# A change to a kernel

A Trainium2 kernel in raw Bass. Each change is traced through the code before it is run; then its result is given, and at the end why.

## The kernel

This version passes the check below. Parts that the changes do not touch are left out, as marked.

~~~python
from contextlib import ExitStack
import concourse.bass as bass
from concourse import mybir
F32 = mybir.dt.float32
BF16 = mybir.dt.bfloat16
I32 = mybir.dt.int32
ALU = mybir.AluOpType
ACT = mybir.ActivationFunctionType
AX = mybir.AxisListType
P = 128
D = 128
W = D + 1
EPS = 1e-5
BATCH = 7
SKIP = 1 << 17
DIGIT = 256
QUAD = 4
RING = 4
def graph_kernel(nc, x, src, dst, edge_weight, W_enc, b_enc, Wm1, bm1, Wm2, bm2, Wu, bu, gamma, beta,
                 W_out, b_out, W0, b0, W1, b1, fc0, bf0, fc1, bf1, out):
    N = x.shape[0]
    E = src.shape[0]
    T = -(-E // (P * 2 * BATCH)) * 2 * BATCH
    IT = T // (2 * BATCH)
    FULL = E // T
# ... lines 26 to 32 stand in the diff
    UNITS = -(-N // ROWS)
    LAST = N - ROWS
    assert T < DIGIT and N < DIGIT * DIGIT
    with ExitStack() as ctx:
        def sb(name, shape, dt=F32):
            return ctx.enter_context(nc.sbuf_tensor(name, shape, dt))
        def sem(name):
            return ctx.enter_context(nc.semaphore(name))
        def dram(name, shape):
            return nc.dram_tensor(name, shape, F32, kind="Internal").ap()
        msg_sum = dram("msg_sum", [TR, W])
        hop1 = dram("hop1", [TR, W])
        hop2 = dram("hop2", [TR, W])
# ... lines 46 to 51 left out
        before = sb("before", [P, P])
# ... lines 53 to 62 left out
        eps = sb("eps", [P, 1])
        zeros = sb("zeros", [P, ZROWS * W])
        nat = sb("nat", [P, 12, D])
        wT = sb("wT", [P, 9, D])
        gates = sb("gates", [P, 2, 64])
        cols = sb("cols", [P, 7])
        rows = sb("rows", [P, 7, D])
        bfs = sb("bfs", [P, 2])
# ... lines 71 to 75 left out
        raw = sb("raw", [P, 2, T], I32)
        raw_w = sb("raw_w", [P, T])
        edges = sb("edges", [P, T, 4])
# ... lines 79 to 83 left out
        class EdgeSet:
            def __init__(self, name):
                self.same = sb(f"{name}_same", [P, T])
                self.gat = sb(f"{name}_gat", [P, 2, T], I32)
                self.sca = sb(f"{name}_sca", [P, T], I32)
                self.hk = sb(f"{name}_hk", [P, 2])
                self.eq = sb(f"{name}_eq", [P, 4, P])
                self.widx = sb(f"{name}_widx", [P, 2], I32)
        by_dst_set = EdgeSet("dst")
        by_src_set = EdgeSet("src")
# ... lines 94 to 105 left out
        junk = sb("junk", [P, DIGIT])
# ... lines 107 to 111 left out
        st_gat = sb("st_gat", [P, 2, 2, BATCH], I32)
        st_sca = sb("st_sca", [P, 2, BATCH], I32)
        got = sb("got", [P, 2, 2, BATCH, W])
# ... lines 115 to 120 left out
        xin = sb("xin", [P, RING, QUAD, D])
        hin = sb("hin", [P, RING, QUAD, W])
        rin = sb("rin", [P, RING, QUAD, W])
# ... lines 124 to 139 stand in the diff
        s_load = sem("s_load")
        s_edge = sem("s_edge")
        s_fill = sem("s_fill")
        s_zero = sem("s_zero")
# ... lines 144 to 150 stand in the diff
        s_wm = sem("s_wm")
        s_wme = sem("s_wme")
        s_wdone = sem("s_wdone")
        s_dve = sem("s_dve")
        linked = [0]
        def link(dve, ins):
            linked[0] += 1
            ins.then_inc(s_dve, 1)
            dve.wait_ge(s_dve, linked[0])
        s_waited = sem("s_waited")
        def own_wait(eng):
            eng.sem_inc(s_waited, 1)
# ... lines 163 to 165 left out
        class SortPass:
            def __init__(self, name):
                self.hot1 = sem(f"{name}_hot1")
                self.used1 = sem(f"{name}_used1")
                self.total = sem(f"{name}_total")
                self.based = sem(f"{name}_based")
                self.hot2 = sem(f"{name}_hot2")
                self.prefix = sem(f"{name}_prefix")
                self.ranked = sem(f"{name}_ranked")
                self.used2 = sem(f"{name}_used2")
                self.placed = sem(f"{name}_placed")
                self.staged = sem(f"{name}_staged")
                self.sent = [sem(f"{name}_sent{h}") for h in range(2)]
                self.loaded = sem(f"{name}_loaded")
                self.chain = sem(f"{name}_chain")
# ... lines 181 to 191 left out
        def make_hot(dve, target, digit, t):
            for j in range(BATCH):
                ins = dve.tensor_scalar(target[:, j, :], digits_b[:, :], digit[:, bass.ds(t + j, 1)], None,
# ... lines 195 to 235 left out
        def ranks_vector(dve, ph, i, h, first, low):
# ... lines 237 to 249 left out
            if low:
                done = i * 8 + h * 4
# ... lines 252 to 279 left out
        def sort_pool(pool, ph, target):
            pool.wait_ge(ph.placed, 2 * IT)
            def batch(i, h, first):
                t = i * (2 * BATCH) + h * BATCH
                if not first:
                    pool.wait_ge(ph.sent[h], i * (16 * BATCH))
                    own_wait(pool)
                pool.tensor_copy(pos[:, h, :], positions[:, bass.ds(t, BATCH)]).then_inc(ph.staged, 1)
                pool.tensor_copy(load4[:, h, :, :], edges[:, bass.ds(t, BATCH), :]).then_inc(ph.staged, 1)
                pool.wait_ge(ph.staged, i * 4 + 2 * h + 2)
                own_wait(pool)
                for j in range(BATCH):
                    pool.indirect_dma_start(
                        target, bass.IndirectOffsetOnAxis(ap=pos[:, h, j:j + 1], axis=0), load4[:, h, j, :],
                        None, bounds_check=P * T - 1, oob_is_err=False).then_inc(ph.sent[h], 16)
# ... lines 295 to 298 left out
                batch(i, 1, False)
        def sort_load(sp, ph, target):
# ... lines 301 to 314 stand in the diff
            link(dve, dve.tensor_scalar(tmp2[:, :], keyf[:, :], -1.0, head_row[:, 0:1], ALU.mult, ALU.add))
            link(dve, dve.tensor_tensor(tmp1[:, :], tmp1[:, :], tmp2[:, :], ALU.mult))
            link(dve, dve.tensor_tensor(tmp2[:, :], keyf[:, :], tmp1[:, :], ALU.add))
            link(dve, dve.scalar_tensor_tensor(out=tmp2[:, 0:T - 1], in0=es.same[:, 1:T], scalar=float(SKIP),
                                               in1=tmp2[:, 0:T - 1], op0=ALU.mult, op1=ALU.add))
            link(dve, dve.tensor_copy(tmp2[:, T - 1:T], tail_row[:, :]))
            link(dve, dve.tensor_copy(es.sca[:, :], tmp2[:, :]))
            link(dve, dve.tensor_copy(es.hk[:, 0:1], keyf[:, 0:1]))
# ... lines 323 to 351 stand in the diff
                self.sorting = sorting
                name = f"e{turn}"
                self.turn, self.es, self.table, self.gathers, self.layer = turn, es, table, gathers, layer
                self.n = BATCH * len(gathers)
                self.staged = sem(f"{name}_staged")
                self.gat = [sem(f"{name}_gat{h}") for h in range(2)]
                self.used = sem(f"{name}_used")
                if layer is not None:
                    self.turned = sem(f"{name}_turned")
                    self.copied = sem(f"{name}_copied")
                    self.mixed = sem(f"{name}_mixed")
                    self.added = sem(f"{name}_added")
                self.messages = sem(f"{name}_messages")
                self.chain = sem(f"{name}_chain")
                self.summed = sem(f"{name}_summed")
                self.sent = [sem(f"{name}_sent{h}") for h in range(2)]
                self.parts, self.joined, self.joinedc, self.stored = s_parts, s_joined, s_joinedc, s_stored
        def edge_pool(pool, ph):
            es = ph.es
            def gather(i, h, first):
                pool.wait_ge(ph.staged, i * 2 + h + 1)
# ... lines 373 to 404 left out
        def edge_tensor(pe, ph):
            es = ph.es
# ... lines 407 to 440 left out
        def edge_scalar(act, ph):
            def batch(i, h, first):
                if ph.layer is not None:
                    for g in range(2):
# ... lines 445 to 447 left out
                        ins = act.activation(gT[:, g, :, :], turned[g], ACT.Copy).then_inc(ph.copied, 1)
                    act.wait_ge(ph.added, i * 2 + h + 1)
                    if not first:
                        act.wait_ge(ph.summed, i * 2 + h)
                    act.activation(msg[:, :, 0:D], pre[:, :, :], ACT.Relu).then_inc(ph.messages, 1)
                else:
                    act.wait_ge(ph.gat[h], i * (16 * ph.n) + 16 * ph.n)
                    if not first:
                        act.wait_ge(ph.summed, i * 2 + h)
                    for j in range(BATCH):
                        last = act.activation(msg[:, j, :], got[:, h, 0, j, :], ACT.Copy,
                                              scale=wcol[:, bass.ds(i * (2 * BATCH) + h * BATCH + j, 1)])
                    last.then_inc(ph.messages, 1)
            batch(0, 0, True)
            batch(0, 1, False)
# ... lines 463 to 474 stand in the diff
                    dve.wait_ge(ph.mixed, i * 2 + h + 1)
                    if not first:
                        dve.wait_ge(ph.messages, i * 2 + h)
                    dve.tensor_tensor(pre[:, :, :], mixed, ww[:, 7 * ph.layer + 2, :].unsqueeze(1)
                                      .to_broadcast([P, BATCH, D]), ALU.add).then_inc(ph.added, 1)
                dve.wait_ge(ph.messages, i * 2 + h + 1)
                dve.wait_ge(ph.gat[h], i * (16 * ph.n) + 16 * ph.n)
# ... lines 482 to 487 left out
                for j in range(BATCH):
                    last = run[:, 1 - h, BATCH - 1, :] if j == 0 else run[:, h, j - 1, :]
                    ins = dve.scalar_tensor_tensor(out=run[:, h, j, :], in0=last,
                                                   scalar=es.same[:, bass.ds(t + j, 1)], in1=msg[:, j, :],
                                                   op0=ALU.mult, op1=ALU.add)
                    ins.then_inc(ph.chain, 1)
                    dve.wait_ge(ph.chain, i * (2 * BATCH) + h * BATCH + j + 1)
                dve.sem_inc(ph.summed, 1)
                if ph.sorting is not None:
                    ranks_vector(dve, ph.sorting, i, h, i is 0, ph.layer == 0)
            link(dve, dve.memset(run[:, 1, BATCH - 1, :], 0.0))
            if ph.layer is not None:
# ... lines 500 to 507 stand in the diff
                batch(i, 0, False, True)
                batch(i, 1, False, True)
            batch(IT - 1, 0, False, False)
            batch(IT - 1, 1, False, False)
            dve.wait_ge(ph.joined, ph.turn + 1)
            dve.tensor_copy(merged[:, :, :], ps[:, 6, :].rearrange("p (b n) -> p b n", b=2)[:, :, 0:W])\
               .then_inc(ph.joinedc, 1)
        def edge_sync(sp, ph):
# ... lines 516 to 519 left out
            sp.wait_ge(ph.stored, 32 * (ph.turn + 1))
        class Unit:
            def __init__(self, i, c):
                self.round = i + c // RING
                self.slot = c % RING
                self.par = c % 2
                self.u = self.round * RING + self.slot
                self.looped = not isinstance(i, int)
                self.base = LAST if not self.looped and self.u == UNITS - 1 else self.u * ROWS
            def after(self, n):
                return self.looped or self.u >= n
        def in_step(eng, stages):
            depth = max(offset for offset, _ in stages)
            first = -(-depth // RING) + 1
            rounds = UNITS // RING
            def straight(steps):
                for s in steps:
                    for offset, stage in stages:
                        if 0 <= s - offset < UNITS:
                            stage(Unit(0, s - offset))
            straight(range(first * RING))
            with eng.Fori(first, rounds) as i:
                for k in range(RING):
                    for offset, stage in stages:
                        stage(Unit(i, k - offset))
            straight(range(rounds * RING, UNITS + depth))
        s_ab = [sem(f"s_ab{r}") for r in range(RING)]
        s_x = [sem(f"s_x{r}") for r in range(RING)]
        s_res = [sem(f"s_res{r}") for r in range(RING)]
        USES = [len(range(r, UNITS, RING)) for r in range(RING)]
        class DensePhase:
            def __init__(self, turn, a, b, target, layer, late_x, gated):
                name = f"d{turn}"
                self.a, self.b, self.target, self.layer, self.late_x = a, b, target, layer, late_x
                self.gated = gated
                self.turn = turn
                self.ab_before = 32 * (turn - 1)
                self.x_before = 16 * max(0, turn - 2)
                self.turned = sem(f"{name}_turned")
                self.copied = sem(f"{name}_copied")
                self.mixed = sem(f"{name}_mixed")
                if not gated:
                    self.stats = sem(f"{name}_stats")
# ... lines 563 to 569 stand in the diff
                    self.std2 = sem(f"{name}_std2")
                    self.recip2 = sem(f"{name}_recip2")
                    self.added = sem(f"{name}_added")
                if turn == 2:
                    self.turned2 = sem(f"{name}_turned2")
                    self.copied2 = sem(f"{name}_copied2")
# ... lines 576 to 588 stand in the diff
            def x_ready(self, t):
                return (t.round + 1) * 16 + self.x_before * USES[t.slot]
            def res_stored(self, t):
                return t.round * 16 + 16 * (self.turn - 1) * USES[t.slot]
        d1 = DensePhase(1, (x, xin, D), (msg_sum, rin, W), n1_table, 0, False, False)
        d2 = DensePhase(2, (n1_table, hin, D), (msg_sum, rin, W), x1_table, 1, (x, xin), False)
        d3 = DensePhase(3, (hop1, hin, W), (hop2, rin, W), out, None, (x1_table, xin), True)
        def node_rows(tab, base, c):
            return tab[bass.ds(base, ROWS), 0:c].rearrange("(p j) c -> p j c", j=QUAD)
        def dense_sync(sp, ph):
            def load(t):
                if t.after(RING):
                    sp.wait_ge(ph.turned, t.u * 2 - (RING - 1) * 2)
                    if ph.gated:
                        own_wait(sp)
                        sp.wait_ge(ph.degrees, t.u - (RING - 1))
                own_wait(sp)
                for tab, tile, c in (ph.a, ph.b):
                    sp.dma_start(tile[:, t.slot, :, 0:c], node_rows(tab, t.base, c)).then_inc(s_ab[t.slot], 16)
            def load_x(t):
                if t.after(RING):
                    sp.wait_ge(ph.added, t.u - (RING - 1))
                own_wait(sp)
                tab, tile = ph.late_x
                sp.dma_start(tile[:, t.slot, :, :], node_rows(tab, t.base, D)).then_inc(s_x[t.slot], 16)
            def store(t):
                sp.wait_ge(ph.done, t.u + 1)
                if not t.looped and t.u == UNITS - 1:
                    r = (UNITS - 2) % RING
                    sp.wait_ge(s_res[r], 16 * ph.turn * USES[r])
                own_wait(sp)
                sp.dma_start(node_rows(ph.target, t.base, D), res[:, t.slot, :, :]).then_inc(s_res[t.slot], 16)
            if ph.turn == 1:
                in_step(sp, [(0, load), (7, store)])
# ... lines 623 to 629 stand in the diff
            return ps[:, bank, :].rearrange("p (j e) -> p j e", j=QUAD)
        def turn_quad(pe, bank, tile):
# ... lines 632 to 637 stand in the diff
                if t.after(1):
                    pe.wait_ge(ph.copied, t.u * (2 if ph.gated else 3))
                turn_quad(pe, 0, ph.a[1][:, t.slot]).then_inc(ph.turned, 1)
                last = turn_quad(pe, 1, ph.b[1][:, t.slot])
                if not ph.gated:
                    last = pe.transpose(ps[0:QUAD, 2, 0:P], rin[:, t.slot, :, D], ident[:, :])
# ... lines 644 to 652 stand in the diff
                    pe.matmul(acc[:, j * P:(j + 1) * P], aT[:, t.par, 1, j, :], ww[:, 7 * ph.layer + 5, :],
                              start=False, stop=False, skip_group_check=True)
                pe.matmul(acc, cntT[0:5, t.par, :], bias5[:, ph.layer, :, :], start=False, stop=True,
                          skip_group_check=True).then_inc(ph.mixed, 1)
# ... lines 657 to 667 stand in the diff
                if t.after(1):
                    pe.wait_ge(ph.copied2, t.u)
                turn_quad(pe, 5, n2[:, t.par]).then_inc(ph.turned2, 1)
            def products2(t):
                pe.wait_ge(ph.copied2, t.u + 1)
                if t.after(2):
                    pe.wait_ge(ph.added, t.u - 1)
                acc = ps[:, 6 + t.par, :]
# ... lines 676 to 688 left out
        def dense_scalar(act, ph):
            def copies(t):
                for g in range(2):
# ... lines 692 to 694 left out
                    act.activation(aT[:, t.par, g, :, :], quad(g), ACT.Copy).then_inc(ph.copied, 1)
                if not ph.gated:
# ... lines 697 to 829 stand in the diff
        e2 = EdgePhase(2, by_src_set, hop1, [(x1_table, 1, D)], None, None)
        e3 = EdgePhase(3, by_src_set, hop2, [(hop1, 1, W)], None, None)
# ... lines 832 to 837 stand in the diff
                         (nat[:, 1:5, :].rearrange("p (l a) k -> p l (a k)", l=2), Wm1.rearrange("l o k -> o l k")),
# ... lines 839 to 852 left out
                         (rows[:, 6, 64:D], flat(fc1.rearrange("a b -> (a b)"), 64)),
                         (bfs[:, 0:1], flat(bf0, 1)), (bfs[:, 1:2], flat(bf1, 1))):
# ... lines 855 to 869 stand in the diff
            sort_load(sp, low_pass, by_low)
# ... lines 871 to 879 left out
        def _(pool):
# ... lines 881 to 897 left out
            pool.wait_ge(s_zero2, 16 * 2 * ZDMAS)
# ... lines 899 to 904 stand in the diff
            act.activation(wT[:, :, :], ps[:, 0:3, :].rearrange("p b n -> p (b n)")[:, 0:9 * D]
# ... lines 906 to 917 left out
        def _(pe):
# ... lines 919 to 930 left out
            for l in range(2):
                front = nat[:, 0, :] if l == 0 else scaleL[:, 0, :]
                shift = colsB[:, l, :]
# ... lines 934 to 940 left out
                product(7 * l + 6, [(colsB[:, 3 + l, :], ua)])
# ... lines 942 to 948 stand in the diff
            pe.wait_ge(high_pass.used1, 2 * IT)
            pe.sem_inc(high_pass.total, 1)
            dense_tensor(pe, d1)
# ... lines 952 to 967 stand in the diff
            dve.wait_ge(s_const, 5)
# ... lines 969 to 981 left out
            for l in range(2):
                last = dve.tensor_tensor(resid[:, l, :], ident[:, :], wT[:, 4 + 2 * l, :], ALU.add)
# ... lines 984 to 987 left out
            for l in range(2):
                link(dve, dve.tensor_tensor(bias5[:, l, :, :], ident[0:5, 0:QUAD].unsqueeze(2)
                                            .to_broadcast([5, QUAD, D]),
                                            ww[0:5, 7 * l + 6, :].unsqueeze(1).to_broadcast([5, QUAD, D]), ALU.mult))
# ... lines 992 to 1012 stand in the diff
            bases_vector(dve, low_pass, counts)
            edge_vector(dve, e0)
# ... lines 1015 to 1020 left out
            dve.wait_ge(high_pass.loaded, 16)
# ... lines 1022 to 1028 stand in the diff
_INS = ["x", "src", "dst", "edge_weight", "L0_gnn_W_enc", "L0_gnn_b_enc", "L0_gnn_Wm1", "L0_gnn_bm1",
        "L0_gnn_Wm2", "L0_gnn_bm2", "L0_gnn_Wu", "L0_gnn_bu", "L0_gnn_gamma", "L0_gnn_beta", "L0_gnn_W_out",
# ... lines 1031 to 1049 left out
    got = tuple(r.results[0][f"out_{i}_dram"] for i in range(len(_OUTS)))
    return got[0]
~~~

## The check

Each version is built for the chip and then run in the instruction-level simulator with its race detector on. The run must end, and the outputs must be finite and agree with the reference within bounds. A version can fail by a data race, a semaphore race, a deadlock, NaN or inf, wrong values, a read of memory that it has not written, or a refusal by the build. The simulator fills memory that was never written with NaN and refuses most reads of bytes that still belong to an earlier tile.

## Change 1, to the kernel above

~~~diff
--- before.py
+++ after.py
@@ -26,7 +26,7 @@
     REST = E - FULL * T
     HEAD = N + 1
     TAIL = HEAD + P
-    ZROWS = 33
+    ZROWS = 16
     TR = -(-(TAIL + P) // (P * ZROWS)) * P * ZROWS
     ZDMAS = TR // (P * ZROWS)
     ROWS = QUAD * P
@@ -124,16 +124,19 @@
         res = sb("res", [P, RING, QUAD, D])
         aT = sb("aT", [P, 2, 2, QUAD, P])
         cntT = sb("cntT", [5, 2, P])
-        stats = sb("stats", [P, 2, 2, QUAD, 6])
-        mv = sb("mv", [P, 2, 2, QUAD, 2])
-        sd = sb("sd", [P, 2, 2, QUAD])
-        rstd = sb("rstd", [P, 2, 2, QUAD])
+        stats = sb("stats", [P, 2, RING, QUAD, 6])
+        mv = sb("mv", [P, 2, RING, QUAD, 2])
+        sd = sb("sd", [P, 2, RING, QUAD])
+        rstd = sb("rstd", [P, 2, RING, QUAD])
+        shift = sb("shift", [P, RING, QUAD])
         n2 = sb("n2", [P, 2, QUAD, D])
         n2T = sb("n2T", [P, 2, QUAD, P])
-        vout = sb("vout", [P, 2, QUAD, D])
+        vout = sb("vout", [P, RING, QUAD, D])
         dg = sb("dg", [P, RING, 4, QUAD, 2])
-        yy = sb("yy", [P, 2, 3, QUAD, D])
-        tt = sb("tt", [P, 2, 3, QUAD, 2])
+        yy = sb("yy", [P, RING, 2, QUAD, D])
+        tt = sb("tt", [P, RING, 3, QUAD, 2])
+        wfc = sb("wfc", [P, 2])
+        cfc = sb("cfc", [P, 2])
         b3f = sb("b3f", [1, 3, D])
         b3b = sb("b3b", [1, 3, QUAD, D], BF16)
         ps = ctx.enter_context(nc.psum_tensor("ps", [P, 8, 512], F32))
@@ -144,7 +147,6 @@
         s_zero2 = sem("s_zero2")
         s_c0 = sem("s_c0")
         s_const = sem("s_const")
-        s_constd = sem("s_constd")
         s_wt = sem("s_wt")
         s_wte = sem("s_wte")
         s_wd = sem("s_wd")
@@ -301,14 +303,9 @@
             for h in range(2):
                 sp.wait_ge(ph.sent[h], 16 * BATCH * IT)
             sp.dma_start(edges[:, :, :], target.rearrange("(p t) c -> p t c", t=T)).then_inc(ph.loaded, 16)
-        class SetPrep:
-            def __init__(self, name):
-                self.diag = sem(f"{name}_diag")
-                self.keys = sem(f"{name}_keys")
-                self.masked = sem(f"{name}_masked")
-                self.count = sem(f"{name}_count")
-        dst_prep, src_prep = SetPrep("dprep"), SetPrep("sprep")
-        def prep_vector(dve, es, ph):
+        prep_diag, prep_keys, prep_masked, prep_count = (sem("prep_diag"), sem("prep_keys"), sem("prep_masked"),
+                                                         sem("prep_count"))
+        def prep_vector(dve, es, turn):
             link(dve, dve.memset(es.same[:, 0:1], 0.0))
             link(dve, dve.tensor_tensor(es.same[:, 1:T], keyf[:, 0:T - 1], keyf[:, 1:T], ALU.is_equal))
             link(dve, dve.tensor_scalar(tmp1[:, :], keyf[:, :], keyf[:, 0:1], None, ALU.is_equal))
@@ -323,29 +320,29 @@
             link(dve, dve.tensor_copy(es.hk[:, 1:2], keyf[:, T - 1:T]))
             for b in range(2):
                 dve.tensor_scalar(merge_d[:, b, :], ident[:, :], es.hk[:, b:b + 1], None,
-                                  ALU.mult).then_inc(ph.diag, 1)
-            dve.wait_ge(ph.keys, 1)
+                                  ALU.mult).then_inc(prep_diag, 1)
+            dve.wait_ge(prep_keys, turn + 1)
             for a in range(2):
                 for b in range(2):
                     link(dve, dve.tensor_scalar(es.eq[:, 2 * a + b, :], ps[:, 6, b * P:(b + 1) * P],
                                                 es.hk[:, a:a + 1], None, ALU.is_equal))
                     earlier = upto if (a, b) == (0, 1) else before
                     dve.tensor_tensor(merge_f[:, 2 * a + b, :], es.eq[:, 2 * a + b, :], earlier[:, :],
-                                      ALU.mult).then_inc(ph.masked, 1)
-            dve.wait_ge(ph.count, 1)
+                                      ALU.mult).then_inc(prep_masked, 1)
+            dve.wait_ge(prep_count, turn + 1)
             link(dve, dve.tensor_scalar(merge_w[:, :], ps[:, 6, 2 * P:2 * P + 2], 0.0, float(SKIP), ALU.is_gt, ALU.mult))
             link(dve, dve.tensor_tensor(es.widx[:, :], merge_w[:, :], es.hk[:, :], ALU.add))
-        def prep_tensor(pe, es, ph):
-            pe.wait_ge(ph.diag, 2)
+        def prep_tensor(pe, es, turn):
+            pe.wait_ge(prep_diag, turn * 2 + 2)
             for b in range(2):
                 last = pe.matmul(ps[:, 6, b * P:(b + 1) * P], ones[:, :], merge_d[:, b, :], start=True, stop=True)
-            last.then_inc(ph.keys, 1)
-            pe.wait_ge(ph.masked, 4)
+            last.then_inc(prep_keys, 1)
+            pe.wait_ge(prep_masked, turn * 4 + 4)
             for b in range(2):
                 for a in range(2):
                     last = pe.matmul(ps[:, 6, 2 * P + b:2 * P + b + 1], merge_f[:, 2 * a + b, :], ones[:, 0:1],
                                      start=(a == 0), stop=(a == 1))
-            last.then_inc(ph.count, 1)
+            last.then_inc(prep_count, 1)
         s_parts, s_joined, s_joinedc, s_stored = sem("parts"), sem("joined"), sem("joinedc"), sem("stored")
         class EdgePhase:
             def __init__(self, turn, es, table, gathers, layer, sorting):
@@ -463,12 +460,14 @@
             with act.Fori(1, IT) as i:
                 batch(i, 0, False)
                 batch(i, 1, False)
+        def stage_gather(dve, ph, i, h):
+            t = i * (2 * BATCH) + h * BATCH
+            dve.tensor_copy(st_gat[:, h, 0:len(ph.gathers), :],
+                            ph.es.gat[:, 2 - len(ph.gathers):2, bass.ds(t, BATCH)]).then_inc(ph.staged, 1)
         def edge_vector(dve, ph):
             es = ph.es
             def stage(i, h):
-                t = i * (2 * BATCH) + h * BATCH
-                dve.tensor_copy(st_gat[:, h, 0:len(ph.gathers), :],
-                                es.gat[:, 2 - len(ph.gathers):2, bass.ds(t, BATCH)]).then_inc(ph.staged, 1)
+                stage_gather(dve, ph, i, h)
             def batch(i, h, first, ahead):
                 t = i * (2 * BATCH) + h * BATCH
                 if ph.layer is not None:
@@ -500,8 +499,9 @@
                 link(dve, dve.memset(msg[:, :, D:W], 1.0))
             elif ph.gathers[0][2] == D:
                 link(dve, dve.memset(got[:, :, 0, :, D:W], 1.0))
-            stage(0, 0)
-            stage(0, 1)
+            if ph.turn:
+                stage(0, 0)
+                stage(0, 1)
             batch(0, 0, True, True)
             batch(0, 1, False, True)
             with dve.Fori(1, IT - 1) as i:
@@ -563,7 +563,7 @@
                     self.var = sem(f"{name}_var")
                     self.std = sem(f"{name}_std")
                     self.recip = sem(f"{name}_recip")
-                    self.norm = sem(f"{name}_norm")
+                    self.shifted = sem(f"{name}_shifted")
                 if turn > 1:
                     self.stats2 = sem(f"{name}_stats2")
                     self.var2 = sem(f"{name}_var2")
@@ -576,13 +576,17 @@
                     self.mixed2 = sem(f"{name}_mixed2")
                 if gated:
                     self.degrees = sem(f"{name}_degrees")
+                    self.deg_chain = sem(f"{name}_deg_chain")
                     self.scaled = sem(f"{name}_scaled")
+                    self.gate_chain = sem(f"{name}_gate_chain")
                     self.gate = sem(f"{name}_gate")
                     self.gate_open = sem(f"{name}_gate_open")
-                    self.deg_chain = sem(f"{name}_deg_chain")
+                    self.biased = sem(f"{name}_biased")
+                    self.clipped = sem(f"{name}_clipped")
                     self.joined = sem(f"{name}_joined")
                     self.summed = sem(f"{name}_summed")
-                    self.ca = sem(f"{name}_ca")
+                else:
+                    self.norm = sem(f"{name}_norm")
                 self.done = self.norm if turn == 1 else sem(f"{name}_done")
             def ab_ready(self, t):
                 return (t.round + 1) * 32 + self.ab_before * USES[t.slot]
@@ -623,7 +627,7 @@
             elif ph.turn == 2:
                 in_step(sp, [(0, load), (5, load_x), (11, store)])
             else:
-                in_step(sp, [(0, load), (2, load_x), (8, store)])
+                in_step(sp, [(0, load), (4, load_x), (12, store)])
             for r in range(RING):
                 sp.wait_ge(s_res[r], 16 * ph.turn * USES[r])
         def quad(bank):
@@ -632,6 +636,10 @@
             for j in range(QUAD):
                 last = pe.transpose(quad(bank)[:, j, :], tile[:, j, 0:D], ident[:, :])
             return last
+        def gate_bank(t):
+            return (2, 7)[t.par]
+        def product_bank(ph, t):
+            return 3 + (t.par if ph.turn == 2 else t.slot)
         def dense_tensor(pe, ph):
             def transposes(t):
                 pe.wait_ge(s_ab[t.slot], ph.ab_ready(t))
@@ -644,9 +652,10 @@
                 last.then_inc(ph.turned, 1)
             def products(t):
                 pe.wait_ge(ph.copied, t.u * 3 + 3)
-                if t.after(2):
-                    pe.wait_ge(ph.norm, t.u - 1)
-                acc = ps[:, 3 + t.par, :]
+                keep = 2 if ph.turn == 2 else RING
+                if t.after(keep):
+                    pe.wait_ge(ph.norm, t.u - keep + 1)
+                acc = ps[:, product_bank(ph, t), :]
                 for j in range(QUAD):
                     pe.matmul(acc[:, j * P:(j + 1) * P], aT[:, t.par, 0, j, :], ww[:, 7 * ph.layer + 3, :],
                               start=(j == 0), stop=False, skip_group_check=True)
@@ -657,11 +666,14 @@
             def gated_products(t):
                 pe.wait_ge(ph.copied, t.u * 2 + 2)
                 if t.after(2):
-                    pe.wait_ge(ph.scaled, t.u - 1)
+                    pe.wait_ge(ph.gate, t.u - 1)
                 for j in range(QUAD):
                     for g in range(2):
-                        last = pe.matmul(ps[:, 3 + t.par, j * P + 64 * g:j * P + 64 * (g + 1)],
-                                         aT[:, t.par, g, j, :], gates[:, g, :], start=True, stop=True)
+                        pe.matmul(ps[:, product_bank(ph, t), j * P + 64 * g:j * P + 64 * (g + 1)],
+                                  aT[:, t.par, g, j, :], gates[:, g, :], start=True, stop=True)
+                        col = 2 * j + g
+                        last = pe.matmul(ps[:, gate_bank(t), col:col + 1], aT[:, t.par, g, j, :], wfc[:, g:g + 1],
+                                         start=True, stop=True)
                 last.then_inc(ph.mixed, 1)
             def transposes2(t):
                 pe.wait_ge(ph.norm, t.u + 1)
@@ -697,133 +709,159 @@
                     act.activation(cntT[0:QUAD, t.par, :], ps[0:QUAD, 2, 0:P], ACT.Copy).then_inc(ph.copied, 1)
             def deviation(t):
                 act.wait_ge(ph.var, t.u + 1)
-                act.activation(sd[:, 0, t.par, :], mv[:, 0, t.par, :, 1], ACT.Sqrt,
+                act.activation(sd[:, 0, t.slot, :], mv[:, 0, t.slot, :, 1], ACT.Sqrt,
                                bias=eps[:, 0:1]).then_inc(ph.std, 1)
             def copies2(t):
                 act.wait_ge(ph.turned2, t.u + 1)
                 if t.after(2):
                     act.wait_ge(ph.mixed2, t.u - 1)
                 act.activation(n2T[:, t.par, :, :], quad(5), ACT.Copy).then_inc(ph.copied2, 1)
-            def gates_(t):
+            def first_norm(t):
+                if ph.turn == 1:
+                    if t.after(RING):
+                        act.wait_ge(s_res[t.slot], ph.res_stored(t))
+                    target = res[:, t.slot]
+                else:
+                    if t.after(2):
+                        act.wait_ge(ph.turned2, t.u - 1)
+                    target = n2[:, t.par]
+                act.wait_ge(ph.shifted, t.u + 1)
+                for j in range(QUAD):
+                    last = act.activation(target[:, j, :], quad(product_bank(ph, t))[:, j, :], ACT.Identity,
+                                          bias=shift[:, t.slot, j:j + 1], scale=rstd[:, 0, t.slot, j:j + 1])
+                last.then_inc(ph.norm, 1)
+            def open_gates(t):
+                if t.par == 0:
+                    return
                 act.wait_ge(ph.gate, t.u + 1)
-                act.activation(tt[:, t.par, 1, :, :], tt[:, t.par, 0, :, :], ACT.Sigmoid).then_inc(ph.gate_open, 1)
+                for slot in (t.slot - 1, t.slot):
+                    act.activation(tt[:, slot, 1, :, :], tt[:, slot, 0, :, :], ACT.Sigmoid).then_inc(ph.gate_open, 1)
+            def clip(t):
+                act.wait_ge(ph.biased, t.u + 1)
+                act.activation(yy[:, t.slot, 0], yy[:, t.slot, 1], ACT.Relu).then_inc(ph.clipped, 1)
             def deviation2(t):
                 act.wait_ge(ph.var2, t.u + 1)
-                act.activation(sd[:, 1, t.par, :], mv[:, 1, t.par, :, 1], ACT.Sqrt,
+                act.activation(sd[:, 1, t.slot, :], mv[:, 1, t.slot, :, 1], ACT.Sqrt,
                                bias=eps[:, 0:1]).then_inc(ph.std2, 1)
+            def deviations2(t):
+                if t.par == 0:
+                    return
+                act.wait_ge(ph.var2, t.u + 1)
+                for slot in (t.slot - 1, t.slot):
+                    act.activation(sd[:, 1, slot, :], mv[:, 1, slot, :, 1], ACT.Sqrt,
+                                   bias=eps[:, 0:1]).then_inc(ph.std2, 1)
             if ph.turn == 1:
-                in_step(act, [(0, copies), (2, deviation)])
+                in_step(act, [(0, copies), (2, deviation), (3, first_norm)])
             elif ph.turn == 2:
-                in_step(act, [(0, copies), (2, deviation), (4, copies2), (6, deviation2)])
+                in_step(act, [(0, copies), (3, first_norm), (2, deviation), (4, copies2), (6, deviation2)])
             else:
-                in_step(act, [(0, copies), (2, gates_), (3, deviation2)])
+                in_step(act, [(0, copies), (3, open_gates), (4, clip), (7, deviations2)])
         def dense_vector(dve, ph):
             def moments(k, t, value, s_stats, s_var):
                 for j in range(QUAD):
-                    last = dve.bn_stats(stats[:, k, t.par, j, :], value[:, j, :])
+                    last = dve.bn_stats(stats[:, k, t.slot, j, :], value[:, j, :])
                 last.then_inc(s_stats, 1)
                 dve.wait_ge(s_stats, t.u + 1)
                 own_wait(dve)
                 for j in range(QUAD):
-                    last = dve.bn_aggr(mv[:, k, t.par, j, :], stats[:, k, t.par, j, :])
+                    last = dve.bn_aggr(mv[:, k, t.slot, j, :], stats[:, k, t.slot, j, :])
                 last.then_inc(s_var, 1)
-            def normalise(k, t, value, target, s_recip):
-                dve.reciprocal(rstd[:, k, t.par, :], sd[:, k, t.par, :]).then_inc(s_recip, 1)
-                dve.wait_ge(s_recip, t.u + 1)
-                for j in range(QUAD):
-                    last = dve.tensor_scalar(target[:, j, :], value[:, j, :], mv[:, k, t.par, j, 0:1],
-                                             rstd[:, k, t.par, j:j + 1], ALU.subtract, ALU.mult)
-                return last
             def first_moments(t):
                 dve.wait_ge(ph.mixed, t.u + 1)
-                moments(0, t, quad(3 + t.par), ph.stats, ph.var)
-            def first_norm(t):
-                if ph.turn == 1:
-                    if t.after(RING):
-                        dve.wait_ge(s_res[t.slot], ph.res_stored(t))
-                    target = res[:, t.slot]
-                else:
-                    if t.after(2):
-                        dve.wait_ge(ph.turned2, t.u - 1)
-                    target = n2[:, t.par]
+                moments(0, t, quad(product_bank(ph, t)), ph.stats, ph.var)
+            def first_scales(t):
                 dve.wait_ge(ph.std, t.u + 1)
-                normalise(0, t, quad(3 + t.par), target, ph.recip).then_inc(ph.norm, 1)
+                dve.reciprocal(rstd[:, 0, t.slot, :], sd[:, 0, t.slot, :]).then_inc(ph.recip, 1)
+                dve.wait_ge(ph.recip, t.u + 1)
+                dve.scalar_tensor_tensor(out=shift[:, t.slot, :], in0=mv[:, 0, t.slot, :, 0], scalar=-1.0,
+                                         in1=rstd[:, 0, t.slot, :], op0=ALU.mult, op1=ALU.mult)\
+                   .then_inc(ph.shifted, 1)
             def residual(t):
                 dve.wait_ge(s_x[t.slot], ph.x_ready(t))
                 dve.wait_ge(ph.mixed2, t.u + 1)
-                if t.after(2):
-                    dve.wait_ge(ph.done, t.u - 1)
-                dve.tensor_tensor(vout[:, t.par, :, :], quad(6 + t.par), xin[:, t.slot, :, :],
+                if t.after(RING):
+                    dve.wait_ge(ph.done, t.u - RING + 1)
+                dve.tensor_tensor(vout[:, t.slot, :, :], quad(6 + t.par), xin[:, t.slot, :, :],
                                   ALU.add).then_inc(ph.added, 1)
                 dve.wait_ge(ph.added, t.u + 1)
-                moments(1, t, vout[:, t.par], ph.stats2, ph.var2)
+                moments(1, t, vout[:, t.slot], ph.stats2, ph.var2)
             def last_norm(t):
                 if t.after(RING):
                     dve.wait_ge(s_res[t.slot], ph.res_stored(t))
                 dve.wait_ge(ph.std2, t.u + 1)
-                normalise(1, t, vout[:, t.par], res[:, t.slot], ph.recip2).then_inc(ph.done, 1)
-            DEGREE_STEPS, GATE_STEPS = 5, 3
-            def step(t, steps, signal, n, ins):
-                ins.then_inc(signal, 1)
-                dve.wait_ge(signal, t.u * steps + n)
+                dve.reciprocal(rstd[:, 1, t.slot, :], sd[:, 1, t.slot, :]).then_inc(ph.recip2, 1)
+                dve.wait_ge(ph.recip2, t.u + 1)
+                for j in range(QUAD):
+                    last = dve.tensor_scalar(res[:, t.slot, j, :], vout[:, t.slot, j, :], mv[:, 1, t.slot, j, 0:1],
+                                             rstd[:, 1, t.slot, j:j + 1], ALU.subtract, ALU.mult)
+                last.then_inc(ph.done, 1)
+            TINY = 1.1754944e-38
             def degrees(t):
                 dve.wait_ge(s_ab[t.slot], ph.ab_ready(t))
                 deg = dg[:, t.slot]
-                dve.tensor_copy(deg[:, 0, :, 0], hin[:, t.slot, :, D])
-                step(t, DEGREE_STEPS, ph.deg_chain, 1, dve.tensor_copy(deg[:, 0, :, 1], rin[:, t.slot, :, D]))
-                step(t, DEGREE_STEPS, ph.deg_chain, 2,
-                     dve.tensor_scalar(deg[:, 1], deg[:, 0], 0.0, None, ALU.is_gt))
-                step(t, DEGREE_STEPS, ph.deg_chain, 3,
-                     dve.tensor_tensor(deg[:, 2], deg[:, 0], deg[:, 1], ALU.mult))
-                step(t, DEGREE_STEPS, ph.deg_chain, 4,
-                     dve.scalar_tensor_tensor(out=deg[:, 3], in0=deg[:, 2], scalar=1.0, in1=deg[:, 1],
-                                              op0=ALU.add, op1=ALU.subtract))
-                step(t, DEGREE_STEPS, ph.deg_chain, 5, dve.reciprocal(deg[:, 0], deg[:, 3]))
-                dve.tensor_tensor(deg[:, 2], deg[:, 0], deg[:, 1], ALU.mult).then_inc(ph.degrees, 1)
-            def wide(row):
-                return rows[:, row, :].unsqueeze(1).to_broadcast([P, QUAD, D])
+                for g, tile in enumerate((hin, rin)):
+                    last = dve.tensor_scalar(deg[:, 0, :, g], tile[:, t.slot, :, D], TINY, None, ALU.max)
+                last.then_inc(ph.deg_chain, 1)
+                dve.wait_ge(ph.deg_chain, t.u * 2 + 1)
+                dve.reciprocal(deg[:, 1], deg[:, 0]).then_inc(ph.deg_chain, 1)
+                dve.wait_ge(ph.deg_chain, t.u * 2 + 2)
+                dve.scalar_tensor_tensor(out=deg[:, 2], in0=deg[:, 0], scalar=TINY, in1=deg[:, 1], op0=ALU.is_gt,
+                                         op1=ALU.mult).then_inc(ph.degrees, 1)
             def halves(v):
                 return v.rearrange("p j (g c) -> p (j g) c", g=2)
             def each(v):
                 return v.rearrange("p j g -> p (j g)").unsqueeze(2).to_broadcast([P, 2 * QUAD, 64])
             def hops(t):
-                y = yy[:, t.par]
                 dve.wait_ge(ph.degrees, t.u + 1)
                 dve.wait_ge(ph.mixed, t.u + 1)
-                if t.after(2):
-                    dve.wait_ge(ph.joined, t.u - 1)
-                dve.tensor_tensor(halves(y[:, 0]), ps[:, 3 + t.par, :].rearrange("p (m c) -> p m c", c=64),
+                if t.after(RING):
+                    dve.wait_ge(ph.summed, t.u - RING + 1)
+                dve.tensor_tensor(halves(yy[:, t.slot, 0]),
+                                  ps[:, product_bank(ph, t), :].rearrange("p (m c) -> p m c", c=64),
                                   each(dg[:, t.slot, 2]), ALU.mult).then_inc(ph.scaled, 1)
-                dve.wait_ge(ph.scaled, t.u + 1)
-                step(t, GATE_STEPS, ph.ca, 1, dve.tensor_tensor(y[:, 1], y[:, 0], wide(5), ALU.add))
-                step(t, GATE_STEPS, ph.ca, 2, dve.tensor_tensor(y[:, 0], y[:, 1], wide(6), ALU.mult))
-                step(t, GATE_STEPS, ph.ca, 3,
-                     dve.tensor_reduce(tt[:, t.par, 2].rearrange("p j g -> p (j g)"), halves(y[:, 0]), AX.X,
-                                       ALU.add))
-                dve.tensor_tensor(tt[:, t.par, 0], tt[:, t.par, 2],
-                                  bfs[:, :].unsqueeze(1).to_broadcast([P, QUAD, 2]), ALU.add).then_inc(ph.gate, 1)
+                dve.tensor_tensor(tt[:, t.slot, 2].rearrange("p j g -> p (j g)"),
+                                  ps[:, gate_bank(t), 0:2 * QUAD],
+                                  dg[:, t.slot, 2].rearrange("p j g -> p (j g)"), ALU.mult)\
+                   .then_inc(ph.gate_chain, 1)
+                dve.wait_ge(ph.gate_chain, t.u + 1)
+                dve.tensor_tensor(tt[:, t.slot, 0], tt[:, t.slot, 2],
+                                  cfc[:, :].unsqueeze(1).to_broadcast([P, QUAD, 2]), ALU.add).then_inc(ph.gate, 1)
+            def gate_negative(t):
+                dve.wait_ge(ph.clipped, t.u + 1)
+                dve.wait_ge(ph.gate_open, t.u + 1)
+                dve.scalar_tensor_tensor(out=halves(yy[:, t.slot, 1]), in0=halves(yy[:, t.slot, 1]), scalar=0.0,
+                                         in1=each(tt[:, t.slot, 1]), op0=ALU.min, op1=ALU.mult)\
+                   .then_inc(ph.joined, 1)
             def join(t):
-                y = yy[:, t.par]
-                dve.wait_ge(s_x[t.slot], ph.x_ready(t))
-                dve.scalar_tensor_tensor(out=y[:, 2], in0=y[:, 1], scalar=0.0, in1=xin[:, t.slot], op0=ALU.max,
-                                         op1=ALU.add).then_inc(ph.added, 1)
-                dve.wait_ge(ph.gate_open, t.u + 1)
-                dve.scalar_tensor_tensor(out=halves(y[:, 0]), in0=halves(y[:, 1]), scalar=0.0,
-                                         in1=each(tt[:, t.par, 1]), op0=ALU.min, op1=ALU.mult)\
-                   .then_inc(ph.joined, 1)
                 dve.wait_ge(ph.joined, t.u + 1)
                 dve.wait_ge(ph.added, t.u + 1)
-                if t.after(2):
-                    dve.wait_ge(ph.done, t.u - 1)
-                dve.tensor_tensor(vout[:, t.par], y[:, 2], y[:, 0], ALU.add).then_inc(ph.summed, 1)
+                if t.after(RING):
+                    dve.wait_ge(ph.done, t.u - RING + 1)
+                dve.tensor_tensor(vout[:, t.slot], yy[:, t.slot, 0], yy[:, t.slot, 1], ALU.add)\
+                   .then_inc(ph.summed, 1)
                 dve.wait_ge(ph.summed, t.u + 1)
-                moments(1, t, vout[:, t.par], ph.stats2, ph.var2)
+                moments(1, t, vout[:, t.slot], ph.stats2, ph.var2)
             if ph.turn == 1:
-                in_step(dve, [(2, first_moments), (3, first_norm)])
+                in_step(dve, [(3, first_scales), (2, first_moments)])
             elif ph.turn == 2:
-                in_step(dve, [(2, first_moments), (3, first_norm), (6, residual), (7, last_norm)])
+                in_step(dve, [(3, first_scales), (2, first_moments), (7, last_norm), (6, residual)])
             else:
-                in_step(dve, [(0, degrees), (2, hops), (3, join), (4, last_norm)])
+                in_step(dve, [(6, join), (0, degrees), (2, hops), (5, gate_negative), (9, last_norm)])
+        def dense_pool(pool, ph):
+            def bias(t):
+                pool.wait_ge(ph.scaled, t.u + 1)
+                own_wait(pool)
+                pool.tensor_tensor(yy[:, t.slot, 1], yy[:, t.slot, 0],
+                                   rows[:, 5, :].unsqueeze(1).to_broadcast([P, QUAD, D]),
+                                   ALU.add).then_inc(ph.biased, 1)
+            def add_x(t):
+                pool.wait_ge(s_x[t.slot], ph.x_ready(t))
+                own_wait(pool)
+                pool.wait_ge(ph.clipped, t.u + 1)
+                own_wait(pool)
+                pool.tensor_tensor(yy[:, t.slot, 0], yy[:, t.slot, 0], xin[:, t.slot], ALU.add)\
+                    .then_inc(ph.added, 1)
+            in_step(pool, [(3, bias), (5, add_x)])
         zeros_b = sb("zeros_b", [P, 2 * DIGIT], BF16)
         e0 = EdgePhase(0, by_dst_set, msg_sum, [(x, 0, D), (x, 1, D)], 0, low_pass)
         e1 = EdgePhase(1, by_dst_set, msg_sum, [(n1_table, 0, D), (n1_table, 1, D)], 1, high_pass)
@@ -832,6 +870,11 @@
         block = ctx.enter_context(nc.Block())
         @block.sync
         def _(sp):
+            sp.wait_ge(s_fill, 4)
+            for t, s in ((raw[:, 0, :], src), (raw[:, 1, :], dst), (raw_w[:, :], edge_weight)):
+                sp.dma_start(t[0:FULL, :], s[0:FULL * T].rearrange("(p t) -> p t", t=T)).then_inc(s_edge, 16)
+                sp.dma_start(t[FULL:FULL + 1, 0:REST], s[FULL * T:E].rearrange("(a t) -> a t", a=1))\
+                  .then_inc(s_edge, 16)
             n = 0
             for t, s in ((nat[:, 0, :], W_enc), (nat[:, 9, :], W_out),
                          (nat[:, 10:12, :], Wm2.rearrange("l o k -> o l k")),
@@ -855,15 +898,15 @@
                 sp.dma_start(t, s).then_inc(s_load, 16)
                 n += 1
             assert n == LOADS + 1
-            sp.wait_ge(s_fill, 3)
-            for t, s in ((raw[:, 0, :], src), (raw[:, 1, :], dst), (raw_w[:, :], edge_weight)):
-                sp.dma_start(t[0:FULL, :], s[0:FULL * T].rearrange("(p t) -> p t", t=T)).then_inc(s_edge, 16)
-                sp.dma_start(t[FULL:FULL + 1, 0:REST], s[FULL * T:E].rearrange("(a t) -> a t", a=1))\
-                  .then_inc(s_edge, 16)
-            for k, tab in enumerate((msg_sum, hop1, hop2)):
-                v = tab.rearrange("(p a j) c -> p a (j c)", p=P, j=ZROWS)
-                for a in range(ZDMAS):
-                    sp.dma_start(v[:, a, :], zeros[:, :]).then_inc(s_zero if k == 0 else s_zero2, 16)
+            def zero(tab, a, signal):
+                sp.dma_start(tab.rearrange("(p a j) c -> p a (j c)", p=P, j=ZROWS)[:, a, :], zeros[:, :])\
+                  .then_inc(signal, 16)
+            for a in range(ZDMAS):
+                zero(msg_sum, a, s_zero)
+            for a in range(ZDMAS):
+                sp.wait_ge(e0.summed, a + 2)
+                zero(hop1, a, s_zero2)
+                zero(hop2, a, s_zero2)
             edge_sync(sp, e0)
             dense_sync(sp, d1)
             sp.sem_inc(s_whole, 1)
@@ -899,6 +942,7 @@
             edge_pool(pool, e2)
             pool.wait_ge(s_whole, 3)
             edge_pool(pool, e3)
+            dense_pool(pool, d3)
         @block.scalar
         def _(act):
             act.wait_ge(s_wt, 1)
@@ -942,7 +986,7 @@
             product(14, [(scaleL[:, 1, :], wT[:, 8, :])])
             product(15, [(colsB[:, 2, :], wT[:, 8, :])]).then_inc(s_wm, 1)
             pe.wait_ge(s_wdone, 1)
-            prep_tensor(pe, by_dst_set, dst_prep)
+            prep_tensor(pe, by_dst_set, 0)
             totals_tensor(pe, low_pass)
             bases_tensor(pe, low_pass)
             edge_tensor(pe, e0)
@@ -952,16 +996,25 @@
             bases_tensor(pe, high_pass)
             edge_tensor(pe, e1)
             dense_tensor(pe, d2)
-            prep_tensor(pe, by_src_set, src_prep)
+            prep_tensor(pe, by_src_set, 1)
             edge_tensor(pe, e2)
             edge_tensor(pe, e3)
             dense_tensor(pe, d3)
         @block.vector
         def _(dve):
-            dve.memset(zeros[:, :], 0.0).then_inc(s_constd, 1)
+            dve.memset(zeros[:, :], 0.0).then_inc(s_fill, 1)
             dve.memset(raw[:, 0, :], N).then_inc(s_fill, 1)
             dve.memset(raw[:, 1, :], N).then_inc(s_fill, 1)
             dve.memset(raw_w[:, :], 0.0).then_inc(s_fill, 1)
+            dve.wait_ge(s_edge, 16 * 6)
+            link(dve, dve.memset(edges[:, :, 3], 0.0))
+            link(dve, dve.tensor_copy(edges[:, :, 0], raw[:, 0, :]))
+            link(dve, dve.tensor_scalar(edges[:, :, 1], raw[:, 1, :], float(N - 1), None, ALU.min))
+            link(dve, dve.tensor_copy(edges[:, :, 2], raw_w[:, :]))
+            for k in range(2):
+                link(dve, dve.tensor_scalar(by_dst_set.gat[:, k, :], raw[:, k, :], float(N - 1), None, ALU.min))
+            for h in range(2):
+                stage_gather(dve, e0, 0, h)
             dve.memset(eps[:, :], EPS)
             dve.memset(zeros_b[:, :], 0.0)
             dve.memset(cntT[:, :, :], 1.0)
@@ -992,21 +1045,21 @@
                 link(dve, dve.scalar_tensor_tensor(
                     out=bias5[:, l, :, :], in0=ww[0:5, 7 * l + 4, :].unsqueeze(1).to_broadcast([5, QUAD, D]),
                     scalar=ident[0:5, QUAD:QUAD + 1], in1=bias5[:, l, :, :], op0=ALU.mult, op1=ALU.add))
+            for g in range(2):
+                half = slice(64 * g, 64 * (g + 1))
+                link(dve, dve.tensor_tensor_reduce(junk[:, 0:64], gates[:, g, :], rows[:, 6, half], 1.0, 0.0,
+                                                   ALU.mult, ALU.add, wfc[:, g:g + 1]))
+                link(dve, dve.tensor_tensor_reduce(junk[:, 0:64], rows[:, 5, half], rows[:, 6, half], 1.0, 0.0,
+                                                   ALU.mult, ALU.add, cfc[:, g:g + 1]))
+            link(dve, dve.tensor_tensor(cfc[:, :], cfc[:, :], bfs[:, :], ALU.add))
             link(dve, dve.tensor_copy(b3f[:, 0, :], ww[0:1, 15, :]))
             for k in range(3):
                 link(dve, dve.tensor_copy(b3b[:, k, :, :], b3f[:, k, :].unsqueeze(1).to_broadcast([1, QUAD, D])))
                 if k < 2:
                     link(dve, dve.tensor_tensor(b3f[:, k + 1, :], b3f[:, k, :], b3b[:, k, 0, :], ALU.subtract))
             dve.sem_inc(s_wdone, 1)
-            dve.wait_ge(s_edge, 16 * 6)
-            link(dve, dve.memset(edges[:, :, 3], 0.0))
-            link(dve, dve.tensor_copy(edges[:, :, 0], raw[:, 0, :]))
-            link(dve, dve.tensor_scalar(edges[:, :, 1], raw[:, 1, :], float(N - 1), None, ALU.min))
-            link(dve, dve.tensor_copy(edges[:, :, 2], raw_w[:, :]))
-            for k in range(2):
-                link(dve, dve.tensor_scalar(by_dst_set.gat[:, k, :], raw[:, k, :], float(N - 1), None, ALU.min))
             link(dve, dve.tensor_copy(keyf[:, :], raw[:, 1, :]))
-            prep_vector(dve, by_dst_set, dst_prep)
+            prep_vector(dve, by_dst_set, 0)
             digits(dve, digit_next, 8)
             digits(dve, digit_f, 0)
             totals_vector(dve, low_pass)
@@ -1022,7 +1075,7 @@
             link(dve, dve.tensor_copy(keyf[:, :], edges[:, :, 0]))
             link(dve, dve.tensor_copy(by_src_set.gat[:, 1, :], edges[:, :, 1]))
             link(dve, dve.tensor_copy(wcol[:, :], edges[:, :, 2]))
-            prep_vector(dve, by_src_set, src_prep)
+            prep_vector(dve, by_src_set, 1)
             edge_vector(dve, e2)
             edge_vector(dve, e3)
             dense_vector(dve, d3)
~~~

### Trace

1. Inventory, in diff order.
- `ZROWS` 33→16: `zeros`, `TR`, `ZDMAS`.
- `stats`, `mv`, `sd`, `rstd`, `vout`, `yy`, `tt` go to RING slots; new `shift`, `wfc`, `cfc`.
- `s_constd` goes. Eight prep semaphores become four shared ones with `turn` counts, on bank 6.
- `stage_gather` is factored out; e0 stages at kernel start.
- New `shifted`, `gate_chain`, `biased`, `clipped`; `ca` goes; `norm` exists only ungated.
- Sync offsets for d3 are 4 and 12.
- `gate_bank` is 2/7, `product_bank` is 3..6 for d1 and d3.
- `first_norm` moves to ScalarE, the d3 bias and x adds to GpSimd, the gate dot product to TensorE.
- Edge loads come first; hop zeroing is spread over e0.
- `wfc`/`cfc` are computed in setup.

2. Space. `yy` goes from 12 KiB to 16 KiB, `vout` from 4 to 8 KiB, and `zeros` loses 17*129*4 = 8772 bytes. The net is close to zero, so growth is small.

3. Start-up. `sp.wait_ge(s_fill, 4)` is met by four VectorE memsets, `zeros` included, before VectorE reaches `dve.wait_ge(s_edge, 16 * 6)`. Sync issues exactly six edge DMAs straight after its wait. No cycle. Unfilled tails of `raw` hold the memset value. `by_dst_set.gat` is linked before `stage_gather` reads it, and e0 gives `staged` 1 and 2 once only, since `if ph.turn:` skips the second staging. In `batch`, later stages still count on from 2.

4. Zeroing. Does any row stay unwritten? `TR` is a multiple of 128*16 and `ZDMAS` covers it. With N near 10000, TR is 12288 and ZDMAS 6; the last wait is `e0.summed` ≥ 7, below the 2*IT total. e0's batches need nothing later from the sync queue than the msg_sum zeroes, issued before these waits. `pool.wait_ge(s_zero2, 16 * 2 * ZDMAS)` matches 2*ZDMAS DMAs and is a full total.

5. Prep. Turn 0: diag 2, keys 1, masked 4, count 1. Turn 1: waits 4, 2, 8, 2. The increments of turn 1 come after all waits of turn 0, so no foreign increment meets a wait.

6. d1 pipeline. VectorE step s runs `first_scales(s-3)`, needing std(s-3) from ScalarE step s-1, then `first_moments(s-2)`. ScalarE runs `deviation(s-2)`, then `first_norm(s-3)` after shifted(s-3). Unit 4 reuses bank 3: `pe.wait_ge(ph.norm, 1)`, so unit 0 was normalised. Middle unit 9, slot 1: norm ≥ 6, so unit 5 was read. Norm also follows the moments, because shifted follows them on VectorE. `shift` slot 0: `first_scales(4)` waits std 5, which ScalarE raises after `first_norm(0)`. Slot reuse closes there.

7. Does d1's use of banks 5 and 6, or ScalarE's late read of them, meet the sort passes? e0's bank 6 is read for `merged` before the store that d1's loads wait for. e1's gathers wait for the whole-table signal. The banks of `bases_tensor(pe, high_pass)` are in lines left out, so nothing is held against it.

8. Values of d1/d2 norm: `shift = -mean * rstd`, then Identity(rstd*x + shift) equals the old form. Both [P,1] operands sit in SBUF, which ACTIVATE takes, and PSUM input is legal.

9. d2 order. `products(s-1)` waits for norm(s-3), a ScalarE step s action behind `copies(s)`. It needs TensorE to have issued `transposes(s)` first; that stage list is omitted. Given transposes before products, `first_norm(s-3)` needs only shifted(s-3), first in VectorE step s, and std(s-3) from step s-1. No loop. `vout` reuse waits for done of u-4, and `last_norm` precedes `residual` in the step.

10. d3 PSUM. Unit 2 writes gate bank 2 after gate ≥ 1; unit 3 writes bank 7 after gate ≥ 2. Product banks recur at u-4, whose `scaled` read precedes its gate. Unit 3's product bank 6 is not a gate bank; transposes stay in 0 and 1. Each start=True clears bits only, not data, and nothing accumulates across matmuls, so columns 0..7 of the gate bank keep their values as the Trainium skill's PSUM page states in "Only bits are cleared".

11. d3 gates. `open_gates` skips even units. Unit 0 opens with unit 1 at step 4; `gate_negative(0)` runs at step 5 after it. Middle: unit 8 opens at step 12 with 9, used at 13. `deviations2` does unit 8 at step 16, `last_norm(8)` is at step 17. The last unit must be odd: is UNITS even? An odd UNITS would leave the last gate closed and hang. N is not printed; the ring loop with depth 12 needs `UNITS // RING` ≥ 5, and N of 10000 gives 20, last unit 19, odd. Nothing printed shows an odd count.

12. d3 `yy`. Slot 0, unit 4: `hops(4)` waits summed ≥ 1, raised by `join(0)`, which runs first in that same step 6. GpSimd `bias` waits `scaled` and writes yy 1; `clip` overwrites yy 0 only after `biased`; `gate_negative` and `add_x` both wait `clipped` and touch different planes; `join` waits both. GpSimd operands are all SBUF, and its read-after-write across engines goes through semaphores. `tt` plane 0 of unit 4 is written at step 6, after `gate_negative(0)` at step 5 waited for gate_open.

13. d3 sync. `load_x(s-4)` waits added(s-8), GpSimd step s-3. `store(s-12)` follows done(s-12) from VectorE step s-3. `last_norm(s-9)` wants the store of s-13, sync step s-1. Depth 12 gives `first` = 4, equal to depth 11 in d2, so the trip structure holds. At the last step the drain covers UNITS+12.

14. Degrees. max(deg, 2^-126), reciprocal about 8.5e37 (finite), then is_gt zeroes it at the floor. Both counts per unit are 2, matching u*2+1 and u*2+2. A zero degree gives 0 as before.

15. `wfc[k]` = Σ gates[k,c]·fc[c], `cfc` = bias·fc + bf. The gate is deg·(A·wfc) + cfc, algebraically the old sum. Who writes `gates`, `rows` and `bfs` before this read? The loads are issued by sync; the waits on `s_load` and the gates copy are in omitted lines. The bias5 lines just before already depend on `ww`, the product of that chain. Nothing printed contradicts it. The accumulator outputs are each linked before reuse.

16. Weighing. No printed line gives a certain failure. Residual risks are the setup read of `rows`/`bfs`, TensorE order in d2, unit parity, and the bases banks after d1. The riskiest new access is the ring reuse of `yy` across three engines, closed by `dve.wait_ge(ph.summed, t.u - RING + 1)`. The forecast is that it passes.

Verdict before the run: it passes the check (chance of passing: 70 in 100).

### Result

The version passed the check.

## Why change 1 passed

A near version failed with a data race:

~~~text
RaceCondition: Single-core race (core 0)
READ(got) without proper synchronization with prior op WRITE(got) which is DVE instruction #5828, but this READ is only synchronized with DVE instructions through #5825.
Prior Instruction I-8548 : DVE Memset wait:S[s_dve]>=110 out=[dt.float32@got_set+128:[[3612, 128], [1806, 2], [129, 7]]] mode=Const constant=1065353216  update:S[s_dve]++1
Current Instruction I-3452 : ACT Activation wait:S[e2_gat0]>=112 out=[dt.float32@msg_set:[[903, 128], [1, 129]]] in=[dt.float32@got_set:[[3612, 128], [1, 129]], 0, dt.float32@wcol_set:[[196, 128], [1, 1]], 0] func=ActivationFunctionType.Copy 
~~~

From that version to this one (the hunks that bear on the fault; 4 others are left out):

~~~diff
--- before.py
+++ after.py
@@ -495,7 +495,4 @@
                 if ph.sorting is not None:
                     ranks_vector(dve, ph.sorting, i, h, i is 0, ph.layer == 0)
-            if ph.turn:
-                stage(0, 0)
-                stage(0, 1)
             link(dve, dve.memset(run[:, 1, BATCH - 1, :], 0.0))
             if ph.layer is not None:
@@ -503,4 +500,7 @@
             elif ph.gathers[0][2] == D:
                 link(dve, dve.memset(got[:, :, 0, :, D:W], 1.0))
+            if ph.turn:
+                stage(0, 0)
+                stage(0, 1)
             batch(0, 0, True, True)
             batch(0, 1, False, True)
~~~

The easiest place to break is the start of `edge_vector`, which this change edits by putting `stage(0, 0)` and `stage(0, 1)` under `if ph.turn:`. In e2 the gathers fill only D columns, so column D of `got` comes from `link(dve, dve.memset(got[:, :, 0, :, D:W], 1.0))`. ScalarE reads all 129 columns in `act.activation(msg[:, j, :], got[:, h, 0, j, :], ACT.Copy, ...)` and in its first batch it waits only on `ph.gat[h]`.

What orders the memset is indirect. `link` waits for it, then the stages raise `ph.staged`. The gather waits for `ph.staged`, and ScalarE waits for the gather. So the stages must follow the memset.

The near version staged first. Its message names the pair: DVE Memset #5828 on `got`, and the ACT read behind `S[e2_gat0]>=112`, covered only through #5825. That number is likely `stage(0, 0)`, with `stage(0, 1)` and the `run` memset between.

The early staging of e0 escapes this. It has a layer, so it takes the `msg` memset branch, and `edge_scalar` there writes only columns 0:D while VectorE reads column D itself. e3 gathers W columns and needs no memset.

The deciding rule, that a read on one engine of what another engine wrote needs synchronization such as a semaphore chain from the write, fits the message, which calls the read "without proper synchronization"; the skill pages agree that engines are unsynchronized.

The trace in hindsight. The forecast was right. One clause is too narrow: step 9 says that `first_norm(s-3)` in d2 needs only shifted and std, but from unit 2 on it also waits for `ph.turned2` (`act.wait_ge(ph.turned2, t.u - 1)`), which TensorE raises. The decisive place was not reached: step 3 checked staging for e0 and its counts of `staged`, but never the order of staging against the `got` memset in e2, and step 16 named `yy` as the riskiest access. Steps 10 and 12 do close the gate banks and the `yy` ring by real lines.

Step 9 rested on a left-out stage list, step 7 on left-out bank lines, step 15 on left-out load waits, and steps 4 and 11 on a guessed N of 10000. The pass settles these doubts for the tested shape in the simulator; other sizes and a chip were not run.

To carry over. When a change moves or guards the increment that releases a gather, check that every VectorE write into the gather's buffer still completes before that increment if the reader waits only on the gather's semaphore.
